# A change to a kernel

A Trainium2 kernel in raw Bass. Each change is traced through the code before it is run; then its result is given, and at the end why.

## The inputs

From the reference program:

~~~python
kernel_name = 'mk_adj_resnorm_d2_adj_r2_12ec9a'
~~~

The reference program's inputs, by name, type and shape:

~~~text
x: float32 [4096, 128]
adj: float32 [4096, 4096]
L0_gnn_gcn_w: float32 [128, 128]
L0_gnn_gcn_b: float32 [128]
L0_gnn_ln_g: float32 [128]
L0_gnn_ln_b: float32 [128]
L0_gnn_w_in: float32 [128, 512]
L0_gnn_conv_w: float32 [256, 4]
L0_gnn_conv_b: float32 [256]
L0_gnn_w_xp: float32 [256, 40]
L0_gnn_w_dt: float32 [8, 256]
L0_gnn_b_dt: float32 [256]
L0_gnn_A_log: float32 [256, 16]
L0_gnn_D_skip: float32 [256]
L0_gnn_w_out: float32 [256, 128]
L1_gnn_x2: float32 [4096, 128]
L1_gnn_eps1: float32 [1]
L1_gnn_eps2: float32 [1]
L1_gnn_W1: float32 [3, 128, 128]
L1_gnn_b1: float32 [3, 128]
L1_gnn_W2: float32 [3, 128, 128]
L1_gnn_b2: float32 [3, 128]
L1_gnn_Wm: float32 [128, 256]
L1_gnn_bm: float32 [128]
~~~

## The kernel

This version passes the check below. Parts that the changes do not touch are left out, as marked.

~~~python
import concourse.bass as bass
from concourse import mybir
from contextlib import ExitStack
F32 = mybir.dt.float32
ALU = mybir.AluOpType
ACT = mybir.ActivationFunctionType
P = 128
N = 4096
D = 128
T = 512
NC = N // T
JT = T // P
G = 2
Q = 32
S = 16
R = 8
KC = 4
HALO = KC - 1
L = 3
NBLK = N // T
RING = 4
SLOTS = 4
SLOTS_C = 3
AHEAD = 2
KEEP = 5
EPS = 1e-5
PIECES = 2
STAGES = 4
MOVES_0 = 2
WARM, WARM_W = 2, 256
LOG_EXP = "natural_log_exp_and_others"
ROW_B = 16
ROW_DT = (0, 64)
XP = 64
XP_ROWS = 16 + 2 * S
PACK = {}
# ... lines 37 to 43 left out
PACK_W = _at
def row(what, n, columns):
    return [(what, n, m) for m in columns]
ALL = range(NBLK)
ONE, X, X2, X1, DOUBLE = ("x", "x2"), ("x",), ("x2",), ("x1",), ("x2", "x1")
def mixed(*lists):
    return [b for q in range(max(len(p) for p in lists)) for p in lists for b in p[q:q + 1]]
RAMP = row(X, 0, ALL)
FILL_BLOCKS = row(X, 1, ALL)
FILL = {"gcn": 12, "in_x": 7, "x_proj": 3, "dt": 10}
CHUNK_BLOCKS = [
# ... lines 55 to 67 left out
AFTER_BLOCKS = row(X1, 0, (6,)) + row(X1, 1, (6,)) + row(X1, 6, (6,)) + row(X1, 5, (5, 6))
TAIL_BLOCKS = [b for n in range(NC) for b in row(X1, n, (NC - 1,))]
X2_ROWS = (2, 3, 4, 0, 1, 5, 6, 7)
X1_FIRST = (0, 1, 5, 6)
SUMS = [("two", 2, (0, 1)), ("two", 3, (0, 1)),
# ... lines 73 to 79 left out
BANK = [bank for bank, _, _ in SUMS]
LOADS = RAMP + FILL_BLOCKS
FIRST = []
for _blocks in CHUNK_BLOCKS:
    FIRST.append(len(LOADS))
    LOADS = LOADS + _blocks
AFTER_AT = len(LOADS)
LOADS = LOADS + AFTER_BLOCKS
TAIL_AT = len(LOADS)
LOADS = LOADS + TAIL_BLOCKS
assert sorted((part, n, m) for what, n, m in LOADS for part in what) == sorted(
    (part, n, m) for part in ("x", "x1", "x2") for n in range(NC) for m in range(NBLK))
def chunk_blocks(c):
    return CHUNK_BLOCKS[c]
def block_steps(blk):
    return [(part, jt) for part in blk[0] for jt in range(JT)]
def blocks_with(part, n):
    return [i for i, blk in enumerate(LOADS) if part in blk[0] and blk[1] == n]
FIRST_OF = {(part, n): blocks_with(part, n)[0] for part in ("x", "x2") for n in range(NC)}
LAST_OF = {(part, n): blocks_with(part, n)[-1] for part in ("x", "x2") for n in range(NC)}
X2_DOUBLE = [n for n in X2_ROWS if LOADS[LAST_OF["x2", n]][0] == DOUBLE]
SUM_OF = {i: next(q for q, (_, n, ms) in enumerate(SUMS) if blk[1] == n and blk[2] in ms)
          for i, blk in enumerate(LOADS) if "x1" in blk[0]}
OPENS = [min(i for i in SUM_OF if SUM_OF[i] == q) for q in range(len(SUMS))]
CLOSES = [max(i for i in SUM_OF if SUM_OF[i] == q) for q in range(len(SUMS))]
assert CLOSES == sorted(CLOSES)
def sum_before(no):
    return max([q for q in range(no) if BANK[q] == BANK[no]], default=-1)
def origin(c):
    return 4
def mlps(c):
    if c == 0:
        return []
    if c < NC - 1:
        return [(c - 1, (24, 26, 28, 30))]
    return [(6, (6, 9, 12, 15)), (7, (24, 26, 28, 30))]
def chain_steps(c):
    table = {}
    def put(unit, half, name, n):
        table.setdefault((unit, half), []).append((name, n))
    put(0, 1, "z", c)
    if c:
        put(1, 1, "out", c - 1)
    for q, halves in mlps(c):
        for l, at in enumerate(halves):
            put(at // 2, at % 2, f"mlp{l}", q)
    if c + 1 < NC:
        at = tuple(2 * origin(c) + q for q in (-2, 4, 9, 12))
        for name, q in zip(("gcn", "in_x", "x_proj", "dt"), at):
            put(q // 2, q % 2, name, c + 1)
    return table
COST = {"z": 2, "out": 2, "in_x": 2}
# ... lines 132 to 158 left out
BLOCKS = [spread_blocks(c) for c in range(NC)]
def unit_of(i, q):
    return next(((c, u) for c in range(NC) for u in range(S) for h in range(2)
                 for b, lo, hi in BLOCKS[c][u][h] if b == i and lo <= q < hi), None)
UNIT_OF = {i: unit_of(i, len(block_steps(LOADS[i])) - 1) for i in range(FIRST[0], FIRST[-1] + len(chunk_blocks(NC - 1)))}
def rows_complete(n, part):
    i = LAST_OF[part, n]
    return unit_of(i, block_steps(LOADS[i]).index((part, JT - 1)))
def sums_added(c, unit):
    return sum(1 for i in CLOSES if i in UNIT_OF and UNIT_OF[i] < (c, unit))
def sums_here(c, unit):
    before = (c, unit - 1) if unit else (c - 1, S - 1)
    return [no for no, i in enumerate(CLOSES) if UNIT_OF.get(i) == before]
# ... lines 172 to 176 left out
def two_layer_graph_kernel(nc, blocks, x_d, x2_d, pack_d, w_dt_d, eps1_d, eps2_d, bm_d, gb_d, rows_d, out_d):
    ctx = ExitStack()
    with ctx:
        def sb(name, shape, dt=F32):
            return ctx.enter_context(nc.sbuf_tensor(name, shape, dt))
        def pb(name, shape=(P, T)):
            return ctx.enter_context(nc.psum_tensor(name, list(shape), F32))
        def sem(name):
            return ctx.enter_context(nc.semaphore(name))
# ... lines 186 to 189 left out
        resid = sb("resid", [P, N // P, D])
        dt_ = sb("dt", [P, 2, G, T])
        dtu = sb("dtu", [P, 2, G, T])
        gate = sb("gate", [P, G, T])
# ... lines 194 to 198 left out
        state = sb("state", [P, S, G])
# ... lines 200 to 215 left out
        A = sb("A", [P, G, S])
# ... lines 217 to 228 left out
        def w(name):
            return pack[:, PACK[name][0]:PACK[name][1]]
# ... lines 231 to 238 left out
        sq4 = sq[:, :].rearrange("p (t n) -> p t n", t=JT)
# ... lines 240 to 243 left out
        p_two = pb("p_two")
        p_dA = [pb("p_dA0"), pb("p_dA1")]
        p_h = pb("p_h", (P, G, T))
        p_m = pb("p_m")
        p_m4 = p_m[:, :].rearrange("p (t n) -> p t n", t=JT)
        gb_tiles = gb[:, :].rearrange("p (t n) -> p t n", t=1).to_broadcast([P, JT, D])
        bm_tiles = bm[:, :].rearrange("p (t n) -> p t n", t=1).to_broadcast([P, JT, D])
        def both(row):
            return row.rearrange("p (g t) -> p g t", g=1).to_broadcast([P, G, T])
# ... lines 253 to 264 left out
        s_bmul, s_scan, s_cmul = sem("s_bmul"), sem("s_scan"), sem("s_cmul")
        s_state, s_acc = sem("s_state"), sem("s_acc")
        s_px, s_px2, s_ax, s_ax2 = (sem(n) for n in ("s_px", "s_px2", "s_ax", "s_ax2"))
        s_h0, s_gcn, s_gb, s_relu, s_hst, s_hrs, s_norm, s_turn, s_h = (sem(n) for n in (
            "s_h0", "s_gcn", "s_gb", "s_relu", "s_hst", "s_hrs", "s_norm", "s_turn", "s_h"))
        s_xc, s_halo, s_xcopy, s_xcv, s_tap, s_conv, s_u = (sem(n) for n in (
            "s_xc", "s_halo", "s_xcopy", "s_xcv", "s_tap", "s_conv", "s_u"))
        s_z, s_zcopy, s_gate = sem("s_z"), sem("s_zcopy"), sem("s_gate")
        s_dbcp, s_xpart, s_xsum, s_dbc = (sem(n) for n in ("s_dbcp", "s_xpart", "s_xsum", "s_dbc"))
        s_dtp, s_abs, s_sp, s_dt, s_dtu, s_yinit = (sem(n) for n in (
            "s_dtp", "s_abs", "s_sp", "s_dt", "s_dtu", "s_yinit"))
        s_yg, s_o, s_r, s_stats, s_rv, s_shift, s_x1 = (sem(n) for n in (
            "s_yg", "s_o", "s_r", "s_stats", "s_rv", "s_shift", "s_x1"))
        s_mm2, s_mr2, s_res0, s_res1, s_two_add = (sem(n) for n in ("s_mm2", "s_mr2", "s_res0", "s_res1", "s_two_add"))
        s_l, s_f, s_mg, s_fr, s_fst, s_fv, s_fin, s_fin_dve = (sem(n) for n in (
            "s_l", "s_f", "s_mg", "s_fr", "s_fst", "s_fv", "s_fin", "s_fin_dve"))
        s_out = [sem(f"s_out{i}") for i in range(STAGES)]
        def wait(eng, s, value):
            if value > 0:
                eng.wait_ge(s, value)
        def filled(i):
            return s_blk[i % RING], 16 * (i // RING + (i % RING >= PIECES))
        def sum_bank(no):
            return {"two": p_two, "x": p_x, "x2": p_x2}[BANK[no]]
        def stage(k):
            return dtu[:, k % STAGES // 2, k % 2, :].rearrange("p (t n) -> p t n", t=JT)
        def last_r(k):
            return prod[:, k % 4 // 2, k % 2, :].rearrange("p (t n) -> p t n", t=JT)
        def fcount(k, l):
            done = 0
            for t in range(NC + 5):
                for ll in (2, 1, 0):
                    kk = t - 1 - ll
                    if 0 <= kk < NC:
                        done += 1
                        if (kk, ll) == (k, l):
                            return done
            return 0
        def normalise(eng, k, tiles, part, s_done):
            if k >= STAGES:
                eng.wait_ge(s_out[k % STAGES], 16 * (k // STAGES))
            eng.wait_ge(s_fv, 2 * part + 2)
            for q in tiles:
                last = eng.tensor_scalar(stage(k)[:, q, :], last_r(k)[:, q, :], mv[:, k % 4, q, 0:1],
                                         rstd[:, k % 4, q:q + 1], ALU.subtract, ALU.mult)
            last.then_inc(s_done, 1)
        def end_parts(k):
            if not 0 <= k < NC:
                return []
            if k < NC - 1:
                return [(k, slice(0, JT))]
            return [(k, slice(0, JT // 2)), (k + 1, slice(JT // 2, JT))]
        def layer_bank(l):
            return (p_dA[0][:, :], p_dA[1][:, :], p_h[:, 0, :])[l]
        def merge_bank(part):
            return (p_h[:, 1, :], p_m[:, :])[part % 2].rearrange("p (t n) -> p t n", t=JT)
        block = ctx.enter_context(nc.Block())
        @block.sync
        def _(sp_):
            def load(i):
                _, n, m = LOADS[i]
                wait(sp_, s_blk_used, i - RING + 1)
                sp_.dma_start(ring[:, i % RING, :, :], blocks[n, m]).then_inc(s_blk[i % RING], 16)
            for i in range(PIECES):
                for jt in range(JT):
                    sp_.dma_start(ring[:, i, jt, :], blocks[0, i, :, jt]).then_inc(s_tile[JT * i + jt], 16)
            for k in range(PIECES, NBLK):
                load(k)
            for row in ROW_DT:
                sp_.dma_start(w_dt[row:row + R + 1, :], w_dt_d).then_inc(s_wdt, 16)
            sp_.dma_start(scale1[:, :], eps1_d).then_inc(s_consts_in, 16)
            sp_.dma_start(scale2[:, :], eps2_d).then_inc(s_consts_in, 16)
            sp_.dma_start(bm[:, :], bm_d).then_inc(s_consts_in, 16)
            sp_.dma_start(gb[:, :], gb_d).then_inc(s_consts_in, 16)
            for k in range(NBLK):
                load(NBLK + k)
                sp_.dma_start(x2_s[:, JT * k:JT * (k + 1), :], x2_d[k]).then_inc(s_x2s[k], 16)
            for i in range(2 * NBLK, len(LOADS)):
                load(i)
            for k in range(NC - 1):
                if k < NC - 2:
                    sp_.wait_ge(s_fin, k + 1)
                else:
                    sp_.wait_ge(s_fin_dve, 1)
                sp_.dma_start(out_d[k], stage(k)).then_inc(s_out[k % STAGES], 16)
            k = NC - 1
            for h, s_done, value in ((0, s_fin, NC - 1), (1, s_fin_dve, 2)):
                tiles = slice(h * JT // 2, (h + 1) * JT // 2)
                sp_.wait_ge(s_done, value)
                sp_.dma_start(out_d[k][:, tiles, :], stage(k)[:, tiles, :]).then_inc(s_out[k % STAGES], 16)
            for q in range(STAGES):
                sp_.wait_ge(s_out[q], 16 * (NC // STAGES + (q == k % STAGES)))
        @block.tensor
        def _(pe):
            def first(i, part, jt):
                _, n, m = LOADS[i]
                bank, tiles, s_taken, taken = ((p_x, x_s, s_ax, n) if part == "x" else
                                               (p_x2, x2_s, s_ax2, X2_ROWS.index(n)))
                opens = jt == 0 and i == FIRST_OF[part, n]
                closes = jt == JT - 1 and i == LAST_OF[part, n]
                if opens:
                    wait(pe, s_taken, taken)
                if part == "x2" and jt == 0 and i < FIRST[1]:
                    pe.wait_ge(s_x2s[m], 16)
                return pe.matmul(bank[:, :], tiles[:, JT * m + jt, :], ring[:, i % RING, jt, :],
                                 start=opens, stop=closes)
            def second(i, jt, chunk, unit):
# ... lines 372 to 377 left out
                if opens:
                    pe.wait_ge(s_two_add, 2 + sum_before(no))
                    if BANK[no] == "x":
                        pe.wait_ge(s_ax, NC)
                    elif BANK[no] == "x2":
                        pe.wait_ge(s_ax2, NC)
                    else:
                        pe.wait_ge(s_zcopy, G * (chunk + 1))
                        if unit > origin(chunk) and chunk + 1 < NC:
                            pe.wait_ge(s_dt, G * (chunk + 1) + 1)
                return pe.matmul(sum_bank(no)[:, :], x1[:, m % KEEP, jt, :], ring[:, i % RING, jt, :],
                                 start=opens, stop=closes)
            def block_part(i, lo, hi, chunk=NC - 1, unit=S):
                steps = block_steps(LOADS[i])
                if lo == 0 and i >= PIECES:
                    pe.wait_ge(*filled(i))
                for q in range(lo, hi):
                    part, jt = steps[q]
                    last = second(i, jt, chunk, unit) if part == "x1" else first(i, part, jt)
                    if q == len(steps) - 1:
                        last.then_inc(s_blk_used, 1)
                    elif part in ("x", "x2") and jt == JT - 1 and i == LAST_OF[part, LOADS[i][1]]:
                        last.then_inc(s_px if part == "x" else s_px2, 1)
            def adjacency(c, unit, half):
                for i, lo, hi in BLOCKS[c][unit][half]:
                    block_part(i, lo, hi, c, unit)
            def step(name, n):
# ... lines 405 to 413 left out
                elif name == "in_x":
                    pe.wait_ge(s_h, n + 1)
                    if n == 0:
                        pe.wait_ge(s_h0, 1)
                        pe.wait_ge(s_win, 1)
                    pe.matmul(p_m[:, :], w_in[:, 0:P], hr[:, :], start=True, stop=True).then_inc(s_xc, 1)
                    wait(pe, s_zcopy, G * n)
                    if n >= 1:
                        pe.wait_ge(s_two_add, 1 + sums_added(n - 1, origin(n - 1) + 2))
                    pe.matmul(p_two[:, :], w_in[:, P:2 * P], hr[:, :], start=True, stop=True).then_inc(s_xc, 1)
                elif name == "z":
                    pe.wait_ge(s_dt, G * (n + 1))
                    wait(pe, s_res0, n - 1)
                    pe.matmul(p_m[:, :], w_in[:, P * G:P * (G + 1)], hr[:, :], start=True, stop=True).then_inc(s_z, 1)
                    pe.wait_ge(s_two_add, 1 + sums_added(n, 0))
                    pe.matmul(p_two[:, :], w_in[:, P * (G + 1):P * (G + 2)], hr[:, :],
                              start=True, stop=True).then_inc(s_z, 1)
                elif name == "x_proj":
# ... lines 432 to 435 left out
                elif name == "dt":
                    pe.wait_ge(s_dbc, n + 1)
                    for g, bank in ((1, p_two), (0, p_m)):
                        rows = slice(ROW_DT[g], ROW_DT[g] + R + 1)
                        pe.matmul(bank[:, :], w_dt[rows, P * g:P * (g + 1)], dbc[rows, :],
                                  start=True, stop=True).then_inc(s_dtp, 1)
                elif name == "out":
                    pe.wait_ge(s_yg, n + 1)
                    if n < NC - 1:
                        pe.wait_ge(s_zcopy, G * (n + 1) + 1)
                    else:
                        pe.wait_ge(s_res0, NC)
                    for t in range(JT):
                        for g in range(G):
                            last = pe.matmul(p_m4[:, t, :], y[:, n % 2, g, P * t:P * (t + 1)], w_out[:, g, :],
                                             start=g == 0, stop=g == G - 1)
                    last.then_inc(s_o, 1)
                elif name == "mlp0":
                    pe.wait_ge(s_ax2, n + 1)
                    if n < 6:
                        pe.wait_ge(s_dt, G * (n + 3))
                    elif n == 6:
                        pe.wait_ge(s_r, NC - 1)
                    else:
                        pe.wait_ge(s_res0, n)
                    pe.matmul(p_m[:, :], W2[:, 0, :], ax2[:, n % 2, :], start=True, stop=True).then_inc(s_mm2, 1)
                elif name in ("mlp1", "mlp2"):
                    l = int(name[3])
                    pe.wait_ge(s_mr2, L * n + l)
                    pe.matmul(p_m[:, :], W2[:, l, :], mb[:, (l - 1) % 2, :], start=True, stop=True).then_inc(s_mm2, 1)
                elif name == "mlp3":
                    pe.wait_ge(s_mr2, L * n + L)
# ... lines 468 to 474 left out
            for k in range(NBLK):
                if k:
                    pe.wait_ge(s_xs[k], 16)
                if k < PIECES:
                    for jt in range(JT):
                        pe.wait_ge(s_tile[JT * k + jt], 32 if k == 0 and jt < 2 else 16)
                        block_part(k, jt, jt + 1)
                else:
# ... lines 483 to 496 left out
            for c in range(NC):
                table = chain_steps(c)
                for unit in range(S):
                    for half in range(2):
                        for name, n in table.get((unit, half), ()):
                            step(name, n)
                        adjacency(c, unit, half)
            block_part(AFTER_AT, 0, JT)
            block_part(AFTER_AT + 1, 0, JT)
            step("out", NC - 1)
            for i in range(AFTER_AT + 2, TAIL_AT):
                block_part(i, 0, JT)
            for t in range(NC + 5):
                if t < NC:
                    block_part(TAIL_AT + t, 0, JT)
                if 0 <= t - 4 < NC:
                    k = t - 4
                    pe.wait_ge(s_f, fcount(k, 2))
                    for part, tiles in end_parts(k):
                        wait(pe, s_fr, part - 1)
                        for jt in range(JT)[tiles]:
                            last = pe.matmul(merge_bank(part)[:, jt, :], sq[:, P * jt:P * (jt + 1)], Wm[:, 0, :],
                                             start=True, stop=True)
                        last.then_inc(s_mg, 1)
                for l, src in ((2, ax[:, 1, :]), (1, hr[:, :]), (0, None)):
                    k = t - 1 - l
                    if 0 <= k < NC:
# ... lines 524 to 526 left out
                        else:
                            pe.wait_ge(s_two_add, SUM_OF[TAIL_AT + k] + 2)
                            wait(pe, s_f, fcount(k - 1, 0))
                            moving = acc2[:, T * k:T * (k + 1)]
                        pe.matmul(layer_bank(l), W1[:, l, :], moving, start=True, stop=True).then_inc(s_l, 1)
        @block.scalar
        def _(act):
            def decay(c, unit):
                i = S * c + unit
                if unit == 0:
                    act.wait_ge(s_dt, G * (c + 1))
                for g in range(G):
                    wait(act, s_scan, G * (i - 1) + g + 1)
                    act.activation(p_dA[g][:, :], dt_[:, c % 2, g, :], ACT.Exp,
                                   scale=A[:, g, unit:unit + 1]).then_inc(s_dA, 1)
            def spread_row(i):
                c, unit = i // S, i % S
                if unit == 0:
                    act.wait_ge(s_rows, 16 * (c + 1))
                wait(act, s_bmul, i - SLOTS + 1)
                act.dma_start(spread[:, i % SLOTS, :],
                              rows_d[c % 2, unit:unit + 1, :].to_broadcast([P, T])).then_inc(s_spread[i % SLOTS], 16)
            def spread_row_C(i):
                c, unit = i // S, i % S
                if unit == 0:
                    act.wait_ge(s_rows, 16 * (c + 1))
                wait(act, s_cmul, i - SLOTS_C + 1)
                act.dma_start(spread_C[:, i % SLOTS_C, :], rows_d[c % 2, S + unit:S + unit + 1, :].to_broadcast([P, T])
                              ).then_inc(s_spread_C[i % SLOTS_C], 16)
            def take_x(n):
                if LOADS[LAST_OF["x", n]][0] == ONE:
                    act.wait_ge(s_px, n - 1)
                else:
                    act.wait_ge(s_blk_used, LAST_OF["x", n] + 1)
                wait(act, s_gcn, n - 1)
                act.activation(ax[:, n % 2, :], p_x[:, :], ACT.Copy).then_inc(s_ax, 1)
            def take_x2(n):
                q = X2_ROWS.index(n)
                if LOADS[LAST_OF["x2", n]][0][-1] == "x2":
                    act.wait_ge(s_blk_used, LAST_OF["x2", n] + 1)
                else:
                    act.wait_ge(s_px2, 1 + X2_DOUBLE.index(n))
                wait(act, s_mm2, 4 * (q - 2) + 1)
                act.activation(ax2[:, q % 2, :], p_x2[:, :], ACT.Copy).then_inc(s_ax2, 1)
            def step(name, n):
                b = n % 2
                if name == "norm":
# ... lines 574 to 577 left out
                    act.wait_ge(s_hrs, 4 * n + 2)
                    act.activation(nrstd_h[:, :], rstd[:, 2 + b, :], ACT.Copy, scale=-1.0).then_inc(s_hrs, 1)
                    act.wait_ge(s_hrs, 4 * n + 3)
                    for t in range(JT):
# ... lines 582 to 589 left out
                elif name == "moves":
                    act.wait_ge(s_turn, n + 1)
                    wait(act, s_z, G * n)
                    for q in range(P // Q if n else MOVES_0):
                        for r in range(P // Q):
# ... lines 595 to 597 left out
                elif name == "in_x":
# ... lines 599 to 601 left out
                    else:
                        act.wait_ge(s_conv, G * n)
                        act.activation(xcv[:, :, 0:HALO], xcv[:, :, T:T + HALO], ACT.Copy).then_inc(s_halo, 1)
                        act.wait_ge(s_halo, n)
                    for g, bank in ((0, p_m), (1, p_two)):
# ... lines 607 to 612 left out
                elif name == "z":
                    wait(act, s_yg, n)
                    for g, bank in ((0, p_m), (1, p_two)):
                        act.wait_ge(s_z, G * n + g + 1)
                        act.activation(gate[:, g, :], bank[:, :], ACT.Identity,
                                       bias=b_xz[:, G + g:G + g + 1]).then_inc(s_zcopy, 1)
                elif name == "silu":
                    wait(act, s_dtu, n)
                    wait(act, s_yinit, G * n)
                    for g, bank in ((0, p_m), (1, p_two)):
                        act.wait_ge(s_conv, G * n + g + 1)
                        act.activation(u[:, g, :], bank[:, :], ACT.Silu).then_inc(s_u, 1)
                elif name == "silu_gate":
                    act.wait_ge(s_zcopy, G * (n + 1))
                    act.activation(gate[:, :, :], gate[:, :, :], ACT.Silu).then_inc(s_gate, 1)
                elif name == "log_exp":
                    act.preload_act_table_set(LOG_EXP)
                elif name == "x_part":
                    act.wait_ge(s_dbcp, n + 1)
                    act.activation(sq[0:XP_ROWS, :], p_m[XP:XP + XP_ROWS, :], ACT.Copy).then_inc(s_xpart, 1)
                elif name == "rows":
                    act.wait_ge(s_xsum, n + 1)
                    act.dma_start(rows_d[b], dbc[ROW_B:ROW_B + 2 * S, :]).then_inc(s_rows, 16)
                    act.activation(dbc[ROW_DT[1]:ROW_DT[1] + R + 1, :], dbc[0:R + 1, :], ACT.Copy).then_inc(s_dbc, 1)
                elif name == "softplus":
                    for q, (g, bank) in enumerate(((1, p_two), (0, p_m))):
                        act.wait_ge(s_dtp, G * n + q + 1)
                        act.activation(dt_[:, b, g, :], bank[:, :], ACT.Abs).then_inc(s_abs, 1)
                    act.wait_ge(s_abs, 3 * n + 2)
                    act.activation(dt_[:, b, :, :], dt_[:, b, :, :], ACT.Exp, scale=-1.0).then_inc(s_abs, 1)
                    act.wait_ge(s_abs, 3 * n + 3)
                    act.activation(dt_[:, b, :, :], dt_[:, b, :, :], ACT.Ln, bias=1.0).then_inc(s_sp, 1)
                elif name == "y_init":
                    wait(act, s_o, n - 1)
                    for g in range(G):
                        act.activation(y[:, b, g, :], u[:, g, :], ACT.Copy,
                                       scale=D_skip[:, g:g + 1]).then_inc(s_yinit, 1)
                elif name == "x1":
                    act.wait_ge(s_stats, 2 * (n + 1))
# ... lines 652 to 654 left out
                    act.wait_ge(s_rv, 3 * n + 2)
                    wait(act, s_x1, n)
                    act.activation(nrstd[:, :], rstd[:, b, :], ACT.Copy, scale=-1.0).then_inc(s_rv, 1)
                    act.wait_ge(s_rv, 3 * n + 3)
                    for t in range(JT):
# ... lines 660 to 662 left out
                    if n >= KEEP:
                        act.wait_ge(s_blk_used, max(i for i in SUM_OF if LOADS[i][2] == n - KEEP) + 1)
                        act.wait_ge(s_res1, n - KEEP + 1)
                    for t in range(JT):
# ... lines 667 to 674 left out
            def steps_of(c):
                table = {}
                def put(unit, name, n):
                    table.setdefault(unit, []).append((name, n))
# ... lines 679 to 687 left out
                if c + 1 < NC:
# ... lines 689 to 691 left out
                    put(o + 2, "in_x", c + 1)
                    put(o + 3, "silu", c + 1)
                    put(o + 3, "silu_gate", c)
                    put(o + 3, "log_exp", c)
                    put(o + 4, "x_part", c + 1)
                    put(o + 5, "rows", c + 1)
                    put(o + 6, "softplus", c + 1)
                    put(o + 7, "y_init", c + 1)
                return table
            act.dma_start(x_s[:, 0, :], x_d[0, :, 0]).then_inc(s_tile[0], 16)
            act.dma_start(x_s[:, 1:JT, :], x_d[0, :, 1:JT]).then_inc(s_tile[1], 16)
            for k in range(1, NBLK):
                if k == 2:
                    act.wait_ge(s_tile[1], 32)
# ... lines 706 to 711 left out
            act.preload_act_table_set(LOG_EXP)
            act.wait_ge(s_pack, 16)
            act.activation(A[:, :, :], w("A_log").rearrange("p (g s) -> p g s", g=G), ACT.Exp).then_inc(s_A, 1)
            act.wait_ge(s_A, 1)
            act.activation(A[:, :, :], A[:, :, :], ACT.Copy, scale=-1.0).then_inc(s_A, 1)
            take_x(0)
            for name in ("norm", "moves", "in_x", "silu", "log_exp", "x_part", "rows", "softplus", "y_init"):
                step(name, 0)
                if name == "norm":
                    act.wait_ge(s_scales, 1)
                if name == "rows":
                    for i in range(AHEAD):
                        spread_row(i)
            act.wait_ge(s_A, 2)
            for i in range(SLOTS_C):
                spread_row_C(i)
                if AHEAD + i < SLOTS:
# ... lines 729 to 752 left out
            for t in range(NC + 5):
                for l, dst in ((2, sq[:, :]), (1, ax[:, 1, :]), (0, hr[:, :])):
                    k = t - 1 - l
                    if 0 <= k < NC:
                        act.wait_ge(s_l, fcount(k, l))
                        if l == 2:
                            wait(act, s_mg, k)
                        act.activation(dst, layer_bank(l), ACT.Relu, bias=b1[:, l:l + 1],
                                       scale=scale1[:, :] if l == 0 else 1.0).then_inc(s_f, 1)
# ... lines 762 to 768 left out
        @block.vector
        def _(dve):
            def scans(c, unit):
                i = S * c + unit
                dve.wait_ge(s_bmul, i + 1)
                wait(dve, s_cmul, i)
                wait(dve, s_state, i)
                for g in range(G):
                    dve.wait_ge(s_dA, G * i + g + 1)
                    first = 0.0 if c == 0 else state[:, unit, g:g + 1]
                    dve.tensor_tensor_scan(p_h[:, g, :], p_dA[g][:, :], bh[:, i % 3, g, :], first,
                                           ALU.mult, ALU.add).then_inc(s_scan, 1)
            def times_C(c, unit):
                i = S * c + unit
                wait(dve, s_acc, i - 1)
                dve.wait_ge(s_spread_C[i % SLOTS_C], 16 * (i // SLOTS_C + 1))
                dve.wait_ge(s_scan, G * (i + 1))
                dve.tensor_copy(state[:, unit, :], p_h[:, :, T - 1]).then_inc(s_state, 1)
                dve.tensor_tensor(prod[:, i % 2, :, :], p_h[:, :, :], both(spread_C[:, i % SLOTS_C, :]),
                                  ALU.mult).then_inc(s_cmul, 1)
            def taps(n, g):
                bank = (p_m, p_two)[g]
                dve.wait_ge(s_xcv, G * n + g + 1)
                for k in range(KC - 1):
                    if k:
                        dve.wait_ge(s_tap, (KC - 2) * (G * n + g) + k)
                    dve.scalar_tensor_tensor(out=bank[:, :], in0=xcv[:, g, k:k + T], scalar=conv_w[:, g, k:k + 1],
                                             in1=bank[:, :], op0=ALU.mult, op1=ALU.add
                                             ).then_inc(s_tap if k < KC - 2 else s_conv, 1)
            def add_sum(no):
                n = SUMS[no][1]
                dve.wait_ge(s_blk_used, CLOSES[no] + 1)
                dve.tensor_tensor(acc2[:, T * n:T * (n + 1)], sum_bank(no)[:, :], acc2[:, T * n:T * (n + 1)],
                                  ALU.add).then_inc(s_two_add, 1)
            def statistics(src, s_st, n):
                for t in range(JT):
                    last = dve.bn_stats(bn6[:, t, :], src[:, t, :])
                last.then_inc(s_st, 1)
                dve.wait_ge(s_st, 2 * n + 1)
            def aggregate(s_st, b):
                for t in range(JT):
                    last = dve.bn_aggr(mv[:, b, t, :], bn6[:, t, :])
                return last
            def step(name, n):
                b = n % 2
                if name == "stats":
                    dve.wait_ge(s_gcn, n + 1)
                    dve.scalar_tensor_tensor(out=sq4, in0=gb_tiles, scalar=-1.0, in1=p_m4,
                                             op0=ALU.mult, op1=ALU.max).then_inc(s_gb, 1)
                    dve.wait_ge(s_gb, n + 1)
                    dve.tensor_tensor(sq4, sq4, gb_tiles, ALU.add).then_inc(s_relu, 1)
                    dve.wait_ge(s_relu, n + 1)
                    for t in range(JT):
                        last = dve.bn_stats(bn6[:, t, :], sq4[:, t, :])
                    last.then_inc(s_hst, 1)
                    dve.wait_ge(s_hst, 2 * n + 1)
                    for t in range(JT):
                        last = dve.bn_aggr(mv[:, 2 + b, t, :], bn6[:, t, :])
                    last.then_inc(s_hst, 1)
                elif name == "turn":
                    dve.wait_ge(s_norm, n + 1)
                    wait(dve, s_h, n)
                    dve.transpose(turned[:, :, :].rearrange("p t n -> p (t n)"), sq[:, :]).then_inc(s_turn, 1)
                elif name == "moves":
# ... lines 833 to 840 left out
                elif name == "x_sum":
                    dve.wait_ge(s_xpart, n + 1)
                    wait(dve, s_dtp, G * n)
                    wait(dve, s_rows, 16 * n)
                    wait(dve, s_x1, n - 1)
                    if n == 0:
                        dve.wait_ge(s_one_row, 1)
                    dve.scalar_tensor_tensor(out=dbc[0:XP_ROWS, :], in0=p_m[0:XP_ROWS, :], scalar=one_row[0:XP_ROWS, :],
                                             in1=sq[0:XP_ROWS, :], op0=ALU.add, op1=ALU.add).then_inc(s_xsum, 1)
                elif name == "dt_sum":
                    dve.wait_ge(s_sp, n + 1)
                    for g, bank in ((1, p_two), (0, p_m)):
                        dve.scalar_tensor_tensor(out=dt_[:, b, g, :], in0=bank[:, :], scalar=0.0, in1=dt_[:, b, g, :],
                                                 op0=ALU.max, op1=ALU.add).then_inc(s_dt, 1)
                elif name == "dtu":
                    dve.wait_ge(s_dt, G * (n + 1))
                    dve.wait_ge(s_u, G * (n + 1))
                    dve.tensor_tensor(dtu[:, b, :, :], dt_[:, b, :, :], u[:, :, :], ALU.mult).then_inc(s_dtu, 1)
                elif name == "gate_y":
                    dve.wait_ge(s_acc, S * (n + 1))
                    dve.wait_ge(s_gate, n + 1)
                    dve.tensor_tensor(y[:, b, :, :], y[:, b, :, :], gate[:, :, :], ALU.mult).then_inc(s_yg, 1)
                elif name == "out":
                    dve.wait_ge(s_o, n + 1)
                    wait(dve, s_dtp, G * min(n + 1, NC))
                    dve.tensor_tensor(r4, p_m4, x_s[:, JT * n:JT * (n + 1), :], ALU.add).then_inc(s_r, 1)
                    dve.wait_ge(s_r, n + 1)
                    statistics(r4, s_stats, n)
                    aggregate(s_stats, b).then_inc(s_stats, 1)
                elif name == "mlp3":
# ... lines 871 to 873 left out
                    if rows in X1_FIRST:
                        dve.wait_ge(s_res1, rows + 1)
                        dve.tensor_tensor(tiles, p_m4, tiles, ALU.add).then_inc(s_res0, 1)
                    else:
                        dve.tensor_tensor(tiles, p_m4, bm_tiles, ALU.add).then_inc(s_res0, 1)
            def steps_of(c):
                table = {}
                def put(unit, place, name, n):
                    table.setdefault((unit, place), []).append((name, n))
                if c:
                    put(0, 1, "gate_y", c - 1)
                    put(2, 0, "out", c - 1)
                for q, halves in mlps(c):
                    unit = halves[L] // 2
                    put(min(unit + 1, S - 1), int(unit == S - 1), "mlp3", q)
                if c + 1 < NC:
                    o = origin(c)
                    put(o - 1, 0, "stats", c + 1)
                    put(o, 0, "turn", c + 1)
                    put(o + 3, 0, "taps0", c + 1)
                    put(o + 3, 1, "taps1", c + 1)
                    put(o + 5, 0, "x_sum", c + 1)
                    put(o + 7, 0, "dt_sum", c + 1)
                    put(o + 7, 0, "dtu", c + 1)
                return table
            dve.memset(sq[:, :], 0.0).then_inc(s_idle, 1)
            dve.memset(eps_t[:, :], EPS)
            dve.wait_ge(s_pack, 16)
            dve.wait_ge(s_bxzp, 1)
            dve.tensor_scalar(w_in, w_in, w("ln_g"), None, ALU.mult).then_inc(s_win, 1)
            dve.tensor_copy(b_xz[:, :], p_h[:, 1, 0:2 * G]).then_inc(s_bias, 1)
            dve.wait_ge(s_bias, 1)
            for g in range(G):
# ... lines 907 to 911 left out
            dve.tensor_scalar(scale1[:, :], scale1[:, :], 1.0, 1.0, ALU.add, ALU.add)
            dve.tensor_scalar(scale2[:, :], scale2[:, :], 1.0, 1.0, ALU.add, ALU.add).then_inc(s_scales, 1)
            dve.wait_ge(s_two_add, 1)
            for name in ("stats", "turn", "moves", "taps0", "taps1", "x_sum", "dt_sum", "dtu"):
# ... lines 916 to 928 left out
            dve.wait_ge(s_cmul, S * NC)
            dve.wait_ge(s_acc, S * NC - 1)
            dve.tensor_tensor(y[:, b, :, :], y[:, b, :, :], prod[:, (S * NC - 1) % 2, :, :], ALU.add).then_inc(s_acc, 1)
            dve.wait_ge(s_acc, S * NC)
            dve.wait_ge(s_gate, NC)
            dve.tensor_tensor(y[:, b, :, :], y[:, b, :, :], gate[:, :, :], ALU.mult).then_inc(s_yg, 1)
            for no in sums_here(NC, 0):
                add_sum(no)
            add_sum(SUM_OF[AFTER_AT])
            add_sum(SUM_OF[AFTER_AT + 1])
            step("out", NC - 1)
            for no in range(SUM_OF[AFTER_AT + 2], SUM_OF[TAIL_AT]):
                add_sum(no)
            dve.wait_ge(s_x1, NC)
            dve.wait_ge(s_res1, NC - 1)
            tiles = resid[:, JT * (NC - 1):JT * NC, :]
            dve.tensor_tensor(tiles, tiles, x1[:, (NC - 1) % KEEP, :, :], ALU.add).then_inc(s_res1, 1)
            for t in range(NC + 4):
                if t < NC:
                    add_sum(SUM_OF[TAIL_AT + t])
                k = t - 4
                for part, tiles in end_parts(k):
                    wait(dve, s_fin, k - 3)
                    dve.wait_ge(s_res1, NC if k == NC - 1 else k + 1)
                    dve.wait_ge(s_mg, part + 1)
                    dve.tensor_tensor(last_r(k)[:, tiles, :], merge_bank(part)[:, tiles, :],
                                      resid[:, JT * k:JT * (k + 1), :][:, tiles, :], ALU.add).then_inc(s_fr, 1)
                    dve.wait_ge(s_fr, part + 1)
                    for q in range(JT)[tiles]:
# ... lines 958 to 964 left out
            normalise(dve, NC - 1, range(JT // 2, JT), NC, s_fin_dve)
        @block.gpsimd
        def _(pool):
            def times_B(i):
                c, unit = i // S, i % S
                if unit == 0:
                    pool.wait_ge(s_dtu, c + 1)
                wait(pool, s_scan, G * (i - 2))
                pool.wait_ge(s_spread[i % SLOTS], 16 * (i // SLOTS + 1))
                pool.tensor_tensor(bh[:, i % 3, :, :], both(spread[:, i % SLOTS, :]), dtu[:, c % 2, :, :],
                                   ALU.mult).then_inc(s_bmul, 1)
            def add_product(i):
                c, unit = i // S, i % S
                if unit == 0:
                    pool.wait_ge(s_yinit, G * (c + 1))
                pool.wait_ge(s_cmul, i + 1)
                wait(pool, s_acc, i)
                pool.tensor_tensor(y[:, c % 2, :, :], y[:, c % 2, :, :], prod[:, i % 2, :, :],
                                   ALU.add).then_inc(s_acc, 1)
            def step(name, n):
                if name == "resid":
                    pool.wait_ge(s_x1, n + 1)
                    tiles = resid[:, JT * n:JT * (n + 1), :]
                    if n in X1_FIRST:
                        pool.wait_ge(s_consts_in, 64)
                        pool.tensor_tensor(tiles, bm_tiles, x1[:, n % KEEP, :, :], ALU.add).then_inc(s_res1, 1)
                    else:
                        pool.wait_ge(s_res0, X2_ROWS.index(n) + 1)
                        pool.tensor_tensor(tiles, tiles, x1[:, n % KEEP, :, :], ALU.add).then_inc(s_res1, 1)
            pool.memset(xcv[:, :, 0:HALO], 0.0)
            pool.memset(one_row[:, :], 0.0)
            pool.memset(wx3[:, :, :], 0.0).then_inc(s_zero, 1)
            pool.wait_ge(s_zero, 1)
            pool.affine_select(out=one_row[:, :], in_=one_row[:, :], compare_op=ALU.not_equal, fill=1.0,
                               base=-R, pattern=[[0, 1]], channel_multiplier=1).then_inc(s_one_row, 1)
            pool.memset(acc2[:, :], 0.0).then_inc(s_two_add, 1)
            pool.wait_ge(s_pack, 16)
            pool.tensor_copy(wx3[:, :, 0:R], w_xp[:, :, 0:R])
            pool.tensor_copy(wx3[:, :, ROW_B:ROW_B + S], w_xp[:, :, R:R + S])
            pool.tensor_copy(wx3[:, :, ROW_B + S:ROW_B + 2 * S], w_xp[:, :, R + S:R + 2 * S]).then_inc(s_wx3, 1)
            for i in range(AHEAD):
                times_B(i)
            for c in range(NC):
                for unit in range(S):
                    i = S * c + unit
                    if i:
                        add_product(i - 1)
                    if i + AHEAD < S * NC:
                        times_B(i + AHEAD)
                    if unit == 5 and c:
                        step("resid", c - 1)
            for k in range(NC - 2):
                normalise(pool, k, range(JT), k, s_fin)
            normalise(pool, NC - 1, range(JT // 2), NC - 1, s_fin)
def kernel(**inputs):
    import numpy as np
    import concourse.bacc as bacc
    from concourse.bass_utils import run_bass_kernel_spmd as run
    a = {k.replace("L0_gnn_", "").replace("L1_gnn_", ""): np.asarray(v) for k, v in inputs.items()}
    def rows(m):
        m = m.reshape(m.shape[0], -1)
        return m.reshape(-1, P, m.shape[1]).transpose(1, 0, 2).reshape(P, -1)
# ... lines 1027 to 1044 left out
    d = {k: nc.dram_tensor(k, v.shape, F32, kind="ExternalInput").ap() for k, v in arrays.items()}
    out = nc.dram_tensor("out_tiles", (NC, P, JT, D), F32, kind="ExternalOutput").ap()
    def spread(ap):
        return ap.rearrange("(a n) -> a n", a=1).to_broadcast([P, ap.shape[0]])
    rows_d = nc.dram_tensor("bc_rows", (2, 2 * S, T), F32, kind="Internal").ap()
# ... lines 1050 to 1055 left out
~~~

## The check

Each version is built for the chip and then run in the instruction-level simulator with its race detector on. The run must end, and the outputs must be finite and agree with the reference within bounds. A version can fail by a data race, a semaphore race, a deadlock, NaN or inf, wrong values, a read of memory that it has not written, or a refusal by the build. The simulator fills memory that was never written with NaN and refuses most reads of bytes that still belong to an earlier tile. The race detector takes semaphore waits and drains, with what follows from them, as order. Queue order serves between TensorE's matmuls and transposes, except in the row-tile case below; on another engine it does not order a compute instruction's write after an earlier compute instruction's read, whatever the distance. It also counts as data races, when nothing orders them, two engines on one PSUM bank and 32-partition quadrant, reads included; two matmuls from different row tiles of one tiling mode into one bank and quadrant; and two Pool instructions in which different Q7 cores both read or both write the same 16 partitions, the cores being counted from each operand's start partition. A wait on an engine's compute instruction covers its earlier compute instructions. Most reads of SBUF or PSUM bytes last written under another tensor's name are refused, padding included.

## Change 1, to the kernel above

~~~diff
--- before.py
+++ after.py
@@ -111,8 +111,8 @@
     if c == 0:
         return []
     if c < NC - 1:
-        return [(c - 1, (24, 26, 28, 30))]
-    return [(6, (6, 9, 12, 15)), (7, (24, 26, 28, 30))]
+        return [(c - 1, (25, 27, 29, 31))]
+    return [(6, (6, 9, 12, 15)), (7, (22, 24, 26, 28))]
 def chain_steps(c):
     table = {}
     def put(unit, half, name, n):
@@ -271,8 +271,8 @@
             "s_xc", "s_halo", "s_xcopy", "s_xcv", "s_tap", "s_conv", "s_u"))
         s_z, s_zcopy, s_gate = sem("s_z"), sem("s_zcopy"), sem("s_gate")
         s_dbcp, s_xpart, s_xsum, s_dbc = (sem(n) for n in ("s_dbcp", "s_xpart", "s_xsum", "s_dbc"))
-        s_dtp, s_abs, s_sp, s_dt, s_dtu, s_yinit = (sem(n) for n in (
-            "s_dtp", "s_abs", "s_sp", "s_dt", "s_dtu", "s_yinit"))
+        s_dtp, s_abs, s_sp, s_dtsum, s_dt, s_dtu, s_yinit = (sem(n) for n in (
+            "s_dtp", "s_abs", "s_sp", "s_dtsum", "s_dt", "s_dtu", "s_yinit"))
         s_yg, s_o, s_r, s_stats, s_rv, s_shift, s_x1 = (sem(n) for n in (
             "s_yg", "s_o", "s_r", "s_stats", "s_rv", "s_shift", "s_x1"))
         s_mm2, s_mr2, s_res0, s_res1, s_two_add = (sem(n) for n in ("s_mm2", "s_mr2", "s_res0", "s_res1", "s_two_add"))
@@ -384,7 +384,7 @@
                     else:
                         pe.wait_ge(s_zcopy, G * (chunk + 1))
                         if unit > origin(chunk) and chunk + 1 < NC:
-                            pe.wait_ge(s_dt, G * (chunk + 1) + 1)
+                            pe.wait_ge(s_dtu, G * (chunk + 1) + 1)
                 return pe.matmul(sum_bank(no)[:, :], x1[:, m % KEEP, jt, :], ring[:, i % RING, jt, :],
                                  start=opens, stop=closes)
             def block_part(i, lo, hi, chunk=NC - 1, unit=S):
@@ -422,7 +422,7 @@
                         pe.wait_ge(s_two_add, 1 + sums_added(n - 1, origin(n - 1) + 2))
                     pe.matmul(p_two[:, :], w_in[:, P:2 * P], hr[:, :], start=True, stop=True).then_inc(s_xc, 1)
                 elif name == "z":
-                    pe.wait_ge(s_dt, G * (n + 1))
+                    pe.wait_ge(s_dtu, G * (n + 1))
                     wait(pe, s_res0, n - 1)
                     pe.matmul(p_m[:, :], w_in[:, P * G:P * (G + 1)], hr[:, :], start=True, stop=True).then_inc(s_z, 1)
                     pe.wait_ge(s_two_add, 1 + sums_added(n, 0))
@@ -453,7 +453,7 @@
                 elif name == "mlp0":
                     pe.wait_ge(s_ax2, n + 1)
                     if n < 6:
-                        pe.wait_ge(s_dt, G * (n + 3))
+                        pe.wait_ge(s_dtu, G * (n + 3))
                     elif n == 6:
                         pe.wait_ge(s_r, NC - 1)
                     else:
@@ -502,9 +502,8 @@
                             step(name, n)
                         adjacency(c, unit, half)
             block_part(AFTER_AT, 0, JT)
-            block_part(AFTER_AT + 1, 0, JT)
             step("out", NC - 1)
-            for i in range(AFTER_AT + 2, TAIL_AT):
+            for i in range(AFTER_AT + 1, TAIL_AT):
                 block_part(i, 0, JT)
             for t in range(NC + 5):
                 if t < NC:
@@ -617,7 +616,7 @@
                         act.activation(gate[:, g, :], bank[:, :], ACT.Identity,
                                        bias=b_xz[:, G + g:G + g + 1]).then_inc(s_zcopy, 1)
                 elif name == "silu":
-                    wait(act, s_dtu, n)
+                    wait(act, s_dtu, G * n)
                     wait(act, s_yinit, G * n)
                     for g, bank in ((0, p_m), (1, p_two)):
                         act.wait_ge(s_conv, G * n + g + 1)
@@ -642,6 +641,10 @@
                     act.activation(dt_[:, b, :, :], dt_[:, b, :, :], ACT.Exp, scale=-1.0).then_inc(s_abs, 1)
                     act.wait_ge(s_abs, 3 * n + 3)
                     act.activation(dt_[:, b, :, :], dt_[:, b, :, :], ACT.Ln, bias=1.0).then_inc(s_sp, 1)
+                elif name == "dt_copy":
+                    for q, (g, bank) in enumerate(((1, p_two), (0, p_m))):
+                        act.wait_ge(s_dtsum, G * n + q + 1)
+                        act.activation(dt_[:, b, g, :], bank[:, :], ACT.Copy).then_inc(s_dt, 1)
                 elif name == "y_init":
                     wait(act, s_o, n - 1)
                     for g in range(G):
@@ -696,6 +699,7 @@
                     put(o + 4, "x_part", c + 1)
                     put(o + 5, "rows", c + 1)
                     put(o + 6, "softplus", c + 1)
+                    put(o + 7, "dt_copy", c + 1)
                     put(o + 7, "y_init", c + 1)
                 return table
             act.dma_start(x_s[:, 0, :], x_d[0, :, 0]).then_inc(s_tile[0], 16)
@@ -715,11 +719,11 @@
             act.wait_ge(s_A, 1)
             act.activation(A[:, :, :], A[:, :, :], ACT.Copy, scale=-1.0).then_inc(s_A, 1)
             take_x(0)
-            for name in ("norm", "moves", "in_x", "silu", "log_exp", "x_part", "rows", "softplus", "y_init"):
+            for name in ("norm", "moves", "in_x", "silu", "log_exp", "x_part", "rows", "softplus", "dt_copy", "y_init"):
                 step(name, 0)
                 if name == "norm":
                     act.wait_ge(s_scales, 1)
-                if name == "rows":
+                if name == "softplus":
                     for i in range(AHEAD):
                         spread_row(i)
             act.wait_ge(s_A, 2)
@@ -772,7 +776,7 @@
                 i = S * c + unit
                 dve.wait_ge(s_bmul, i + 1)
                 wait(dve, s_cmul, i)
-                wait(dve, s_state, i)
+                wait(dve, s_state, min(i, S * (NC - 1)))
                 for g in range(G):
                     dve.wait_ge(s_dA, G * i + g + 1)
                     first = 0.0 if c == 0 else state[:, unit, g:g + 1]
@@ -783,7 +787,8 @@
                 wait(dve, s_acc, i - 1)
                 dve.wait_ge(s_spread_C[i % SLOTS_C], 16 * (i // SLOTS_C + 1))
                 dve.wait_ge(s_scan, G * (i + 1))
-                dve.tensor_copy(state[:, unit, :], p_h[:, :, T - 1]).then_inc(s_state, 1)
+                if c < NC - 1:
+                    dve.tensor_copy(state[:, unit, :], p_h[:, :, T - 1]).then_inc(s_state, 1)
                 dve.tensor_tensor(prod[:, i % 2, :, :], p_h[:, :, :], both(spread_C[:, i % SLOTS_C, :]),
                                   ALU.mult).then_inc(s_cmul, 1)
             def taps(n, g):
@@ -813,10 +818,10 @@
                 b = n % 2
                 if name == "stats":
                     dve.wait_ge(s_gcn, n + 1)
-                    dve.scalar_tensor_tensor(out=sq4, in0=gb_tiles, scalar=-1.0, in1=p_m4,
+                    dve.scalar_tensor_tensor(out=p_m4, in0=gb_tiles, scalar=-1.0, in1=p_m4,
                                              op0=ALU.mult, op1=ALU.max).then_inc(s_gb, 1)
                     dve.wait_ge(s_gb, n + 1)
-                    dve.tensor_tensor(sq4, sq4, gb_tiles, ALU.add).then_inc(s_relu, 1)
+                    dve.tensor_tensor(sq4, p_m4, gb_tiles, ALU.add).then_inc(s_relu, 1)
                     dve.wait_ge(s_relu, n + 1)
                     for t in range(JT):
                         last = dve.bn_stats(bn6[:, t, :], sq4[:, t, :])
@@ -850,16 +855,13 @@
                 elif name == "dt_sum":
                     dve.wait_ge(s_sp, n + 1)
                     for g, bank in ((1, p_two), (0, p_m)):
-                        dve.scalar_tensor_tensor(out=dt_[:, b, g, :], in0=bank[:, :], scalar=0.0, in1=dt_[:, b, g, :],
-                                                 op0=ALU.max, op1=ALU.add).then_inc(s_dt, 1)
+                        dve.scalar_tensor_tensor(out=bank[:, :], in0=bank[:, :], scalar=0.0, in1=dt_[:, b, g, :],
+                                                 op0=ALU.max, op1=ALU.add).then_inc(s_dtsum, 1)
                 elif name == "dtu":
-                    dve.wait_ge(s_dt, G * (n + 1))
                     dve.wait_ge(s_u, G * (n + 1))
-                    dve.tensor_tensor(dtu[:, b, :, :], dt_[:, b, :, :], u[:, :, :], ALU.mult).then_inc(s_dtu, 1)
-                elif name == "gate_y":
-                    dve.wait_ge(s_acc, S * (n + 1))
-                    dve.wait_ge(s_gate, n + 1)
-                    dve.tensor_tensor(y[:, b, :, :], y[:, b, :, :], gate[:, :, :], ALU.mult).then_inc(s_yg, 1)
+                    for q, (g, bank) in enumerate(((1, p_two), (0, p_m))):
+                        dve.wait_ge(s_dt, G * n + q + 1)
+                        dve.tensor_tensor(dtu[:, b, g, :], bank[:, :], u[:, g, :], ALU.mult).then_inc(s_dtu, 1)
                 elif name == "out":
                     dve.wait_ge(s_o, n + 1)
                     wait(dve, s_dtp, G * min(n + 1, NC))
@@ -881,7 +883,6 @@
                 def put(unit, place, name, n):
                     table.setdefault((unit, place), []).append((name, n))
                 if c:
-                    put(0, 1, "gate_y", c - 1)
                     put(2, 0, "out", c - 1)
                 for q, halves in mlps(c):
                     unit = halves[L] // 2
@@ -894,7 +895,7 @@
                     put(o + 3, 1, "taps1", c + 1)
                     put(o + 5, 0, "x_sum", c + 1)
                     put(o + 7, 0, "dt_sum", c + 1)
-                    put(o + 7, 0, "dtu", c + 1)
+                    put(o + 7, 1, "dtu", c + 1)
                 return table
             dve.memset(sq[:, :], 0.0).then_inc(s_idle, 1)
             dve.memset(eps_t[:, :], EPS)
@@ -935,9 +936,8 @@
             for no in sums_here(NC, 0):
                 add_sum(no)
             add_sum(SUM_OF[AFTER_AT])
-            add_sum(SUM_OF[AFTER_AT + 1])
             step("out", NC - 1)
-            for no in range(SUM_OF[AFTER_AT + 2], SUM_OF[TAIL_AT]):
+            for no in range(SUM_OF[AFTER_AT + 1], SUM_OF[TAIL_AT]):
                 add_sum(no)
             dve.wait_ge(s_x1, NC)
             dve.wait_ge(s_res1, NC - 1)
@@ -968,7 +968,7 @@
             def times_B(i):
                 c, unit = i // S, i % S
                 if unit == 0:
-                    pool.wait_ge(s_dtu, c + 1)
+                    pool.wait_ge(s_dtu, G * (c + 1))
                 wait(pool, s_scan, G * (i - 2))
                 pool.wait_ge(s_spread[i % SLOTS], 16 * (i // SLOTS + 1))
                 pool.tensor_tensor(bh[:, i % 3, :, :], both(spread[:, i % SLOTS, :]), dtu[:, c % 2, :, :],
@@ -982,7 +982,11 @@
                 pool.tensor_tensor(y[:, c % 2, :, :], y[:, c % 2, :, :], prod[:, i % 2, :, :],
                                    ALU.add).then_inc(s_acc, 1)
             def step(name, n):
-                if name == "resid":
+                if name == "gate_y":
+                    pool.wait_ge(s_acc, S * (n + 1))
+                    pool.wait_ge(s_gate, n + 1)
+                    pool.tensor_tensor(y[:, n % 2, :, :], y[:, n % 2, :, :], gate[:, :, :], ALU.mult).then_inc(s_yg, 1)
+                elif name == "resid":
                     pool.wait_ge(s_x1, n + 1)
                     tiles = resid[:, JT * n:JT * (n + 1), :]
                     if n in X1_FIRST:
@@ -1009,6 +1013,8 @@
                     i = S * c + unit
                     if i:
                         add_product(i - 1)
+                    if unit == 0 and c:
+                        step("gate_y", c - 1)
                     if i + AHEAD < S * NC:
                         times_B(i + AHEAD)
                     if unit == 5 and c:
~~~

### Trace

**1. Hunks in order.**
- `mlps`: chunks 1..6 use halves (25,27,29,31); row 7 in chunk 7 uses (22,24,26,28). Touches `p_m`, `s_mm2`.
- New semaphore `s_dtsum`.
- `second`, `z`, `mlp0`: PE waits move from `s_dt` to `s_dtu`, with the same numbers.
- PE end: `out` now precedes `AFTER_AT + 1`.
- `silu`: waits `s_dtu` at `G * n`.
- New ACT step `dt_copy`: banks to `dt_`, increments `s_dt`; placed at `o + 7` and in the n=0 list.
- n=0 `spread_row` moves behind `softplus`.
- `scans`/`times_C`: no state copy in the last chunk; `s_state` wait capped at 112.
- `stats`: first result goes into `p_m4` in place.
- `dt_sum` writes the bank; `dtu` reads the bank in two halves, 2 increments per chunk, at place 1.
- `gate_y` moves from DVE to Pool.
- DVE end: sum order follows PE.
- `times_B` waits `s_dtu` at `G * (c + 1)`.

**2. mlp halves.** For c=1..6 the halves floor to units 12..15, as 24..30 did. `halves[L] // 2` is 15, so `mlp3` on DVE stays at (15, 1). For row 7, 28 // 2 = 14 puts it at (15, 0). PE `mlp0` for n=7 waits `s_res0` 7; row 6's `mlp3` is at PE unit 7 and DVE unit 8, before PE unit 11. It also waits `s_ax2` 8. Could row 7's x2 finish only after unit 11 and hang PE? `CHUNK_BLOCKS`, `spread_blocks` and the ACT placement of `take_x2` are left out, so this stays unproved.

**3. The dt chain, n=0.** PE `dt` writes `p_two`, then `p_m`. ACT Abs reads each, then Exp and Ln on `dt_[:, 0]`, `s_sp`=1. DVE waits `s_sp` 1, writes `p_two` in place (`s_dtsum` 1) and `p_m` (2). ACT waits 1, copies `p_two` to `dt_` g=1 (`s_dt` 1); waits 2, copies `p_m` (2). DVE `dtu` waits `s_dt` 1 and reads `p_two`, then 2 and reads `p_m`; `s_dtu` 1, 2. Is any bank shared by two engines at once? While ACT reads `p_two`, DVE works on `p_m`; while ACT reads `p_m`, DVE's next read is `p_two`. Each return to a bank has a wait. DVE reading its own in-place result needs a semaphore, since the Trainium skill's VectorE page says the drain does not make a same-engine read-after-write safe; `s_dtsum` then `s_dt` supplies it.

**4. Operands.** `dt_sum` has one PSUM input (`bank`) and one SBUF input (`dt_`); `dtu` has `bank` and `u`; `stats` has `gb_tiles` and `p_m4`, then `p_m4` and `gb_tiles`. The Trainium skill's PSUM page allows VectorE one tensor input from PSUM and 4-byte writes there; all are F32. Nothing illegal.

**5. `dt_` overwritten by ACT.** DVE's read of `dt_[:, b, g]` is finished when `s_dtsum` rises, so the copy is ordered after it. The Ln write is ordered through `s_sp`. Decays of chunk n-2 on the same slot are ordered through `s_dA`, `s_scan` and later ACT waits on `s_scan`. `decay` waits `s_dt` G*(c+1), now ACT's own copies, before reading. Clean.

**6. Reuse of the banks by PE.** In chunk c the dt of c+1 takes `s_dtu` from 2(c+1) to 2(c+2). An opening sum in `p_two` waits 2(c+1)+1: the first `dtu` half is g=1, which is `p_two`. Right half. `z(n)` waits 2(n+1), both. `mlp0(n)` in chunk n+1 waits 2(n+3), the dt of chunk n+2. For n=5 that is 16, the total. Each wait covers the dt chain's last reader of the bank, and that reader follows ACT's copy.

**7. Deadlock in unit 11.** DVE `dt_sum` at (11,0), ACT `dt_copy` in unit 11, DVE `dtu` at (11,1). ACT already waited within a unit on DVE place 0 (`rows` on `x_sum`, unit 9) and place 1 (`silu` on `taps1`, unit 7). A cycle could come from ACT, ahead of `dt_copy`, depending on DVE work beyond `dtu`, or from PE sitting at a `p_two` opening in unit 10 while DVE needs a later PE closing before place 1. The main loops and block spreads are left out; no printed line closes either cycle.

**8. Counts on `s_dtu`.** Printed waits: `silu` 2n, `times_B` 2(c+1), PE as above. `silu(n)` overwrites `u` after both halves of n-1. `times_B` for unit 0 reads both g after both increments. The `dtu` slot b was read by `times_B` of chunk n-2; `scans` has waited `s_bmul` past those. Consistent.

**9. `stats`.** max(-gb, p) goes into `p_m`, then + gb into `sq4`: relu(p + gb) as before. Could PE overwrite `p_m` between the two operations? The next printed writer is `in_x`, which waits `s_h` n+1, after `turn`, hence after `s_relu`. The `gb` wait orders write then read. Values are unchanged.

**10. `gate_y` on Pool.** At c=1, unit 0: `add_product(15)` brings `s_acc` to 16; `gate_y(0)` waits 16 and `s_gate` 1. That is 16 per chunk, right. Each core keeps partitions 16k, and the wait on `s_acc` covers the read of `y`. The last n is 6; n=7 is done by DVE at the end, unchanged. `gate` is rewritten by ACT `z(n)` after `s_yg` n. `y_init(c+1)` uses the same slot as `gate_y(c-1)` and waits `s_o` c, which follows `s_yg` c. Mixed increments of `s_yg`: DVE's eighth follows `s_acc` 128, whose Pool increments follow `gate_y(6)`; ordered. DVE lost its wait on `s_acc` S*(n+1), but `times_C` has its own `s_acc` i-1 for `prod`.

**11. State copy dropped.** In chunk 7, `scans` reads `state` from chunk 6 and waits `s_state` 112 = 16*7, exactly the increments made. The product's read of `p_h` is still guarded by `s_cmul` i. No later chunk needs the state.

**12. End order.** PE: `AFTER_AT`, `out(7)`, then the rest. DVE: that sum, `out`, then `range(SUM_OF[AFTER_AT + 1], ...)`. `CLOSES` is sorted, so no sum is lost or doubled. `out` waits `s_yg` 8 and `s_res0` 8, neither behind the moved sum. No cycle here.

**13. `spread_row` moved.** ACT issues rows 0 and 1 after `softplus`; `s_rows` 16 is still waited. Nothing in DVE's n=0 list before `dtu` needs the spread; Pool waits `s_spread`. Closed.

**14. Weighing.** No fault is found in printed lines. The riskiest new access is DVE reading `p_two`/`p_m` in `dtu` beside ACT's copy, closed by `dve.wait_ge(s_dt, G * n + q + 1)`, with PE held by `s_dtu`. What remains is a possible hang through hidden placement (steps 2 and 7). The forecast is a pass.

Verdict before the run: it passes the check (chance of passing: 77 in 100).

### Result

The version passed the check. It also gave the right result on a Trainium2 chip.

## Why change 1 passed

A near version failed with a data race:

~~~text
PsumBankConflict: PSUM bank conflict (core 0): Activation READ(p_h) and the earlier DVE READ(p_h) both use PSUM bank 5, partitions 0-31, and nothing orders them: the earlier instruction is DVE instruction #40 and engine Activation is only synchronized with DVE instructions through #39.
Prior Instruction I-4189 : DVE TensorTensor wait:S[s_scan]>=2 out=[dt.float32@prod_set:[[2048, 128], [1, 1024]]] in=[dt.float32@p_h_set:[[1024, 128], [1, 1024]], dt.float32@spread_C_set:[[1536, 128], [0, 2], [1, 512]]] op=AluOpType.mult  update:S[s_cmul]++1
[cut]
~~~

From that version to this one (the hunks that bear on the fault; 18 others are left out):

~~~diff
--- before.py
+++ after.py
@@ -532,7 +531,4 @@
         @block.scalar
         def _(act):
-            def save(i):
-                act.wait_ge(s_scan, G * (i + 1))
-                act.activation(state[:, i % S, :], p_h[:, :, T - 1], ACT.Copy).then_inc(s_state, 1)
             def decay(c, unit):
                 i = S * c + unit
@@ -540,6 +536,4 @@
                     act.wait_ge(s_dt, G * (c + 1))
                 for g in range(G):
-                    if g == 1 and 0 < i <= S * (NC - 1):
-                        save(i - 1)
                     wait(act, s_scan, G * (i - 1) + g + 1)
                     act.activation(p_dA[g][:, :], dt_[:, c % 2, g, :], ACT.Exp,
@@ -789,4 +788,6 @@
                 dve.wait_ge(s_spread_C[i % SLOTS_C], 16 * (i // SLOTS_C + 1))
                 dve.wait_ge(s_scan, G * (i + 1))
+                if c < NC - 1:
+                    dve.tensor_copy(state[:, unit, :], p_h[:, :, T - 1]).then_inc(s_state, 1)
                 dve.tensor_tensor(prod[:, i % 2, :, :], p_h[:, :, :], both(spread_C[:, i % SLOTS_C, :]),
                                   ALU.mult).then_inc(s_cmul, 1)
~~~

The sharpest place is `p_h`, which holds each scan's result; that result has two readers: the state copy and the product with `spread_C`. In this version both are DVE instructions in `times_C`, behind `dve.wait_ge(s_scan, G * (i + 1))`. ACT therefore does not touch `p_h` for the state.

In the near version ACT made the copy: `save(i)` waited `s_scan` at `G * (i + 1)` and read `p_h[:, :, T - 1]`. DVE's product waited for the same value. The message names the DVE TensorTensor waiting `S[s_scan]>=2`, which is `times_C` with i = 0; the Activation read is likely `save(0)`, since ACT knew DVE only through #39 and the product is #40. The deciding rule is the checker's, in the message and the stated check: two engines on one PSUM bank and quadrant conflict, reads included. The Trainium skill's PSUM page reports the same for ScalarE and VectorE reads on trn2.

The next scan may overwrite `p_h` only after `wait(dve, s_cmul, i)` and `wait(dve, s_state, min(i, S * (NC - 1)))`. Copies in chunks 0 to 6 make 16 × 7 = 112 increments, so the capped wait is met and still covers every copy that the last chunk reads. A count without the cap would stall from i = 113.

The trace in hindsight. The forecast was right. Step 11 came nearest: it counted 112 `s_state` increments against the cap and named the `s_cmul` guard on `p_h`, but it never asked which engines read `p_h` together, the hazard that the near version shows. Steps 3, 5, 6 and 8 closed the new `dt_copy` and `dtu` bank accesses. Steps 2 and 7 left a possible hang open because block placement is not printed; the pass settles that this version does not hang. Step 12's claim that no sum is lost rests on left-out `SUMS` entries; the pass supports it.

To carry over. When a PSUM read moves between engines, list every reader of that bank and check that some wait orders each pair on different engines, even read against read. When increments are dropped for the last chunk, recount every wait on that semaphore.
